# A change to a kernel

A Trainium2 kernel in Tile for eight cores. Each change is traced through the code before it is run; then its result is given, and at the end why.

## The inputs

From the reference program:

~~~python
kernel_name = 'mk_flamingo_gated_d1_seqx_r8_21f7b5'
~~~

The reference program's inputs, by name, type and shape, before any split over the cores:

~~~text
x: bfloat16 [64, 64, 256]
ctx_2048: bfloat16 [64, 64, 256]
g_xattn: bfloat16 [1]
g_ffn: bfloat16 [1]
L0_xattn_Wq: bfloat16 [256, 256]
L0_xattn_Wk: bfloat16 [256, 256]
L0_xattn_Wv: bfloat16 [256, 256]
L0_ffn_w_gate: bfloat16 [1024, 256]
L0_ffn_w_up: bfloat16 [1024, 256]
L0_ffn_w_down: bfloat16 [256, 1024]
~~~

## The kernel

This version passes the check below.

~~~python
import ml_dtypes
import numpy as np
from concourse import mybir
from concourse.kernels.custom_comms.operand import get_peer_info
from concourse.libnrt import ArmIdentity
BF = mybir.dt.bfloat16
F32 = mybir.dt.float32
ALU = mybir.AluOpType
ACT = mybir.ActivationFunctionType
CORES = ("core_a", "core_b", "hbm")
N_ARMS = 128
def input_shard_spec():
    return {
        "x": (CORES, None, None),
        "ctx_2048": (CORES, None, None),
        "L0_ffn_w_gate": (CORES, None),
        "L0_ffn_w_up": (CORES, None),
        "L0_ffn_w_down": (None, CORES),
    }
def _constants():
    p = np.arange(128)
    ones8 = ((p[:, None] // 8) == (np.arange(32)[None, :] % 16)) * 0.125
    back = [(np.arange(128)[:, None] == 32 * r + (p[None, :] // 8)) for r in range(4)]
    masks = ((p[:, None] // 8) % 4) == np.arange(4)[None, :]
    return np.concatenate([ones8, masks, *back], axis=1).astype(ml_dtypes.bfloat16)
def kernel(tc, ins, outs):
    nc = tc.nc
    x_in, c_in, out = ins["x"], ins["ctx_2048"], outs[0]
    groups = [list(range(8))]
    pa_of = {ArmIdentity(k, n=N_ARMS).logical: ArmIdentity(k, n=N_ARMS).pa for k in range(N_ARMS)}
    with (
        tc.sbuf_pool(name="const", bufs=1) as cp,
        tc.sbuf_pool(name="work", bufs=1) as wp,
        tc.psum_pool(name="psB", bufs=8) as psB,
    ):
        def ps(shape, dt, name):
            return psB.tile(shape, dt, tag="B", name=name)
        wall = wp.tile([128, 8, 768], BF, name="wall")
        recv = wp.tile([128, 8, 4, 256], BF, name="recv")
        with tc.collective(replica_groups=groups, shared_outs=[wall[:], recv[:]], sems=4) as cc:
            x = wp.tile([128, 4, 256], BF, name="x")
            ctx = wp.tile([128, 4, 256], BF, name="ctx")
            wq = wp.tile([128, 2, 256], BF, name="wq")
            wkv = wp.tile([128, 2, 2, 256], BF, name="wkv")
            wgu = wp.tile([128, 2, 256], BF, name="wgu")
            wd = wp.tile([128, 2, 128], BF, name="wd")
            cons = cp.tile([128, 36 + 512], BF, name="cons")
            gg = cp.tile([128, 2], BF, name="gg")
            table = nc.inline_tensor(_constants(), name="own_consts")
            xr = x_in[:, :, :].rearrange("(t b) n d -> (b n) t d", b=2)
            cr = c_in[:, :, :].rearrange("(t b) n d -> (b n) t d", b=2)
            nc.scalar.preload_act_table_set("natural_log_exp_and_others")
            nc.sync.dma_start(x[:, 0:2, :], xr[:, 0:2, :])
            nc.scalar.dma_start(wkv[:, 0], ins["L0_xattn_Wk"][:, :].rearrange("(p two) i -> p two i", two=2))
            nc.sync.dma_start(wkv[:, 1], ins["L0_xattn_Wv"][:, :].rearrange("(p two) i -> p two i", two=2))
            nc.scalar.dma_start(ctx[:, 0:2, :], cr[:, 0:2, :])
            nc.sync.dma_start(wq[:], ins["L0_xattn_Wq"][:, :].rearrange("(o p) i -> p o i", p=128))
            nc.sync.dma_start(ctx[:, 2:4, :], cr[:, 2:4, :])
            nc.sync.dma_start(x[:, 2:4, :], xr[:, 2:4, :])
            nc.sync.dma_start(cons[:], table[:])
            nc.sync.dma_start(gg[:, 1:2], ins["g_ffn"][None, :].to_broadcast([128, 1]))
            nc.sync.dma_start(wgu[:, 0, :], ins["L0_ffn_w_gate"][:, :])
            nc.sync.dma_start(wgu[:, 1, :], ins["L0_ffn_w_up"][:, :])
            nc.sync.dma_start(wd[:], ins["L0_ffn_w_down"][:, :].rearrange("(o p) i -> p o i", p=128))
            nc.sync.dma_start(gg[:, 0:1], ins["g_xattn"][None, :].to_broadcast([128, 1]))
            zeros = cp.tile([128, 512], BF, name="zeros")
            nc.vector.memset(zeros[:], 0.0)
            ident = cp.tile([128, 128], BF, name="ident")
            nc.gpsimd.memset(ident[:], 1.0)
            nc.gpsimd.affine_select(out=ident[:], in_=ident[:], pattern=[[-1, 128]], compare_op=ALU.is_equal,
                                    fill=0.0, base=0, channel_multiplier=1)
            ident = ident[:]
            ones8 = cons[:, 0:32]
            back = [cons[:, 36 + r * 128 : 164 + r * 128] for r in range(4)]
            masks = cp.tile([128, 4], F32, name="masks")
            tg = cp.tile([128, 2], F32, name="tg")
            eps = cp.tile([128, 2], F32, name="eps")
            neghalf = cp.tile([128, 1], F32, name="neghalf")
            nc.gpsimd.memset(neghalf[:], -0.5)
            nc.gpsimd.memset(eps[:, 0:1], 1e-6)
            nc.gpsimd.memset(eps[:, 1:2], 1e-5)
            vbt = wp.tile([128, 4, 32, 9], BF, name="vb")
            nc.gpsimd.memset(vbt[:], 1.0)
            nc.gpsimd.tensor_copy(masks[:], cons[:, 32:36])
            steps = {}
            def step(f):
                steps[f.__name__.rstrip("_")] = f
                return f
            def move(eng, dst, src):
                (eng.copy if eng is nc.scalar else eng.tensor_copy)(dst, src)
            def scaled(eng, dst, src, col):
                if eng is nc.scalar:
                    eng.activation(dst, src, ACT.Copy, scale=col)
                else:
                    eng.tensor_scalar(dst, src, col, None, ALU.mult)
            def rsqrt(dst, src, e, tmp):
                nc.scalar.activation(tmp, src, ACT.Ln, bias=eps[:, e : e + 1])
                nc.scalar.activation(dst, tmp, ACT.Exp, scale=-0.5)
            def halves(h):
                return slice(h * 256, (h + 1) * 256)
            P = {}
            @step
            def fill(n):
                for i in range(n):
                    f = ps([128, 512], F32, "fill")
                    nc.tensor.matmul(f[:], zeros[:, 0:128], zeros[:], start=True, stop=True)
            st = wp.tile([128, 4, 6], F32, name="st")
            mv = wp.tile([128, 4, 2], F32, name="mv")
            rs1 = wp.tile([128, 4], F32, name="rs1")
            xn_t = wp.tile([128, 4, 256], BF, name="xn")
            @step
            def bn(h):
                for t in (h * 2, h * 2 + 1):
                    nc.vector.bn_stats(st[:, t, :], x[:, t, :])
                for t in (h * 2, h * 2 + 1):
                    nc.vector.bn_aggr(mv[:, t, :], st[:, t, :])
            @step
            def rs(h):
                hs = slice(h * 2, h * 2 + 2)
                rsqrt(rs1[:, hs], mv[:, hs, 1], 1, rs1[:, hs])
            @step
            def xn(h):
                for t in (h * 2, h * 2 + 1):
                    nc.vector.tensor_scalar(xn_t[:, t, :], x[:, t, :], mv[:, t, 0:1], rs1[:, t : t + 1], ALU.subtract, ALU.mult)
            cTt = wp.tile([128, 2, 512], BF, name="cT")
            xTt = wp.tile([128, 2, 512], BF, name="xT")
            wT = {w: wp.tile([128, 2, 256], BF, name=w + "T") for w in ("wq", "wk", "wv")}
            def transposed(key, blocks):
                P[key] = pt = ps([128, 1024], BF, key)
                for i, b in enumerate(blocks):
                    nc.tensor.transpose(pt[:, i * 128 : (i + 1) * 128], b, ident)
            def token_blocks(src, h):
                return [src[:, t, ib * 128 : (ib + 1) * 128] for ib in range(2) for t in (h * 2, h * 2 + 1)]
            def weight_blocks(src):
                return [src(ob)[:, ib * 128 : (ib + 1) * 128] for ib in range(2) for ob in range(2)]
            def untile(key, dst, eng):
                move(eng, dst, P[key][:, 0:512].rearrange("p (a b) -> p a b", a=2))
            @step
            def tc_(h):
                transposed("tc%d" % h, token_blocks(ctx, h))
            @step
            def tx(h):
                transposed("tx%d" % h, token_blocks(xn_t, h))
            @step
            def cT(h, eng):
                untile("tc%d" % h, cTt[:, :, halves(h)], eng)
            @step
            def xT(h, eng):
                untile("tx%d" % h, xTt[:, :, halves(h)], eng)
            steps["twk"] = lambda: transposed("twk", weight_blocks(lambda ob: wkv[:, ob, 0, :]))
            steps["twv"] = lambda: transposed("twv", weight_blocks(lambda ob: wkv[:, ob, 1, :]))
            steps["twq"] = lambda: transposed("twq", weight_blocks(lambda ob: wq[:, ob, :]))
            steps["wkT"] = lambda eng: untile("twk", wT["wk"][:], eng)
            steps["wvT"] = lambda eng: untile("twv", wT["wv"][:], eng)
            steps["wqT"] = lambda eng: untile("twq", wT["wq"][:], eng)
            steps["tge"] = lambda: nc.scalar.activation(tg[:], gg[:], ACT.Exp, scale=2.0)
            def gate():
                nc.vector.tensor_scalar(tg[:], tg[:], 1.0, None, ALU.add)
                nc.vector.reciprocal(tg[:], tg[:])
                nc.vector.tensor_scalar(tg[:], tg[:], -2.0, 1.0, ALU.mult, ALU.add)
            steps["tg"] = gate
            mine = wp.tile([128, 768], BF, name="mine")
            @step
            def tf():
                P["tf"] = pt = ps([128, 1024], BF, "tffn")
                for wi in range(2):
                    for ib in range(2):
                        nc.tensor.transpose(pt[:, (wi * 2 + ib) * 128 : (wi * 2 + ib + 1) * 128],
                                            wgu[:, wi, ib * 128 : (ib + 1) * 128], ident)
                for o in range(2):
                    nc.tensor.transpose(pt[:, (4 + o) * 128 : (5 + o) * 128], wd[:, o, :], ident)
            @step
            def mi(eng):
                move(eng, mine[:, 0:512], P["tf"][:, 0:512])
                scaled(eng, mine[:, 512:768], P["tf"][:, 512:768], tg[:, 1:2])
            def share_weights():
                cc.remote_dma_broadcast_einops(wall[:], mine[:], remote_sem=cc.sems[0], repeat="R p f -> S p R f")
                cc.wait_inc(cc.sems[0], 16, acquire=[wall[:]])
            steps["wall"] = share_weights
            knt = wp.tile([128, 2, 512], BF, name="kn")
            qnt = wp.tile([128, 2, 512], BF, name="qn")
            qm = wp.tile([128, 2, 4, 512], BF, name="qm")
            raw = wp.tile([128, 2, 2, 512], BF, name="raw")
            sq = wp.tile([128, 2, 2, 512], BF, name="sq")
            lnq = wp.tile([128, 2, 256], F32, name="lnq")
            rstd_t = wp.tile([128, 2, 256], BF, name="rstd")
            for c, name in enumerate("kq"):
                def proj(h, c=c):
                    P[c, h] = p = ps([128, 512], F32, "kq")
                    w, rhs = ((wT["wk"], cTt), (wT["wq"], xTt))[c]
                    for ft in range(2):
                        for ib in range(2):
                            nc.tensor.matmul(p[:, ft * 256 : (ft + 1) * 256], w[:, ib, ft * 128 : (ft + 1) * 128],
                                             rhs[:, ib, halves(h)], start=ib == 0, stop=ib == 1)
                def square(h, c=c):
                    nc.scalar.activation(sq[:, h, c, :], P[c, h][:], ACT.Square)
                def keep(h, eng, c=c):
                    move(eng, raw[:, h, c, :], P[c, h][:])
                def headsums(h, c=c):
                    if c == 0:
                        P["ss", h] = ps([128, 256], F32, "ss")
                    for ft in range(2):
                        r0 = c * 64 + ft * 32
                        nc.tensor.matmul(P["ss", h][r0 : r0 + 32, :], ones8, sq[:, h, c, ft * 256 : (ft + 1) * 256],
                                         start=True, stop=True)
                def spread(h, c=c):
                    P["rb", c, h] = rb = ps([128, 512], F32, "rb")
                    for ft in range(2):
                        nc.tensor.matmul(rb[:, ft * 256 : (ft + 1) * 256], back[c * 2 + ft], rstd_t[:, h, :],
                                         start=True, stop=True)
                def normed(h, c=c):
                    nc.vector.tensor_tensor(
                        (knt, qnt)[c][:, :, halves(h)], raw[:, h, c, :].rearrange("p (f n) -> p f n", f=2),
                        P["rb", c, h][:].rearrange("p (f n) -> p f n", f=2), ALU.mult)
                for suffix, f in zip("psrhbn", (proj, square, keep, headsums, spread, normed)):
                    steps[name + suffix] = f
            @step
            def rstd(h):
                rsqrt(rstd_t[:, h, :], P["ss", h][:], 0, lnq[:, h, :])
            @step
            def m(h, j, eng):
                scaled(eng, qm[:, :, j, halves(h)], qnt[:, :, halves(h)], masks[:, j : j + 1])
            @step
            def pv(h):
                P["pv", h] = p = ps([128, 2, 256], F32, "pv")
                wv = wT["wv"]
                for t in range(2):
                    c0 = h * 256 + t * 128
                    for ib in range(2):
                        nc.tensor.matmul(p[:, t, 0:128], cTt[:, ib, c0 : c0 + 128], wv[:, ib, 0:128],
                                         start=ib == 0, stop=ib == 1)
                    for b in range(2):
                        for ib in range(2):
                            nc.tensor.matmul(p[(1 - b) * 64 : (2 - b) * 64, t, 128:256],
                                             cTt[:, ib, c0 + b * 64 : c0 + b * 64 + 64], wv[:, ib, 128:256],
                                             start=ib == 0, stop=ib == 1)
            @step
            def vb(t, eng):
                scaled(eng, vbt[:, t, :, 0:8], P["pv", t // 2][:, t % 2, :].rearrange("p (h d) -> p h d", d=8), tg[:, 0:1])
            ex = wp.tile([128, 4, 4, 4, 2, 64], BF, name="ex")
            on = wp.tile([128, 4, 256], BF, name="on")
            x2 = wp.tile([128, 4, 256], BF, name="x2")
            rec = wp.tile([128, 4, 32], F32, name="rec")
            @step
            def S(t, g):
                P["s", t, g] = sp = ps([128, 512], F32, "s")
                for ft in range(2):
                    for b in range(2):
                        tok = slice(t * 128 + b * 64, t * 128 + b * 64 + 64)
                        r = (b + ft) % 2
                        nc.tensor.matmul(
                            sp[r * 64 : (r + 1) * 64, :].rearrange("p (j f n) -> p j f n", j=4, f=2)[:, :, ft, :],
                            knt[g * 32 : (g + 1) * 32, ft, tok], qm[g * 32 : (g + 1) * 32, ft, :, tok],
                            start=True, stop=True)
            @step
            def E(t, g):
                nc.scalar.activation(ex[:, t, g].rearrange("p j f n -> p (j f n)"), P["s", t, g][:], ACT.Exp, scale=8.0**-0.5)
            @step
            def M(t, g):
                if g == 0:
                    P["po", t] = [ps([128, 16, 9], F32, "po") for _ in range(2)]
                for j in range(4):
                    for ft in range(2):
                        i = g * 4 + j
                        for b in range(2):
                            r = (b + ft) % 2
                            rows = slice(r * 64, (r + 1) * 64)
                            nc.tensor.matmul(P["po", t][ft][b * 64 : (b + 1) * 64, i, :], ex[rows, t, g, j, ft, :],
                                             vbt[rows, t, ft * 16 + i, :], start=True, stop=True)
            @step
            def pr(t):
                for ft in range(2):
                    nc.vector.reciprocal(rec[:, t, ft * 16 : (ft + 1) * 16], P["po", t][ft][:, :, 8])
            @step
            def pn(t):
                for ft in range(2):
                    nc.vector.tensor_tensor(
                        on[:, t, ft * 128 : (ft + 1) * 128].rearrange("p (h d) -> p h d", d=8), P["po", t][ft][:, :, 0:8],
                        rec[:, t, ft * 16 : (ft + 1) * 16].unsqueeze(2).to_broadcast([128, 16, 8]), ALU.mult)
            steps["px"] = lambda t: nc.vector.tensor_tensor(x2[:, t, :], on[:, t, :], x[:, t, :], ALU.add)
            xmt = wp.tile([128, 4, 256], BF, name="xm")
            xn2 = wp.tile([128, 2, 512], BF, name="xn2")
            hid = wp.tile([128, 8, 512], BF, name="hid")
            res = wp.tile([128, 4, 256], BF, name="res")
            st2 = wp.tile([128, 4, 6], F32, name="st2")
            mv2 = wp.tile([128, 4, 2], F32, name="mv2")
            rs2 = wp.tile([128, 4], F32, name="rs2")
            act = wp.tile([128, 4, 2, 512], BF, name="act")
            steps["pb"] = lambda t: nc.vector.bn_stats(st2[:, t, :], x2[:, t, :])
            steps["pa"] = lambda t: nc.vector.bn_aggr(mv2[:, t, :], st2[:, t, :])
            steps["pe"] = lambda t: nc.vector.tensor_scalar(rs2[:, t : t + 1], mv2[:, t, 1:2], 1e-5, None, ALU.add)
            steps["pw"] = lambda t: nc.gpsimd.tensor_tensor(rs2[:, t : t + 1], rs2[:, t : t + 1], neghalf[:], ALU.pow)
            steps["xm"] = lambda t: nc.vector.tensor_scalar(
                xmt[:, t, :], x2[:, t, :], mv2[:, t, 0:1], rs2[:, t : t + 1], ALU.subtract, ALU.mult)
            @step
            def tm(t):
                P["tm", t] = pt = ps([128, 2, 128], BF, "tm")
                for ib in range(2):
                    nc.tensor.transpose(pt[:, ib, :], xmt[:, t, ib * 128 : (ib + 1) * 128], ident)
            steps["xt"] = lambda t: nc.vector.tensor_copy(xn2[:, :, t * 128 : (t + 1) * 128], P["tm", t][:])
            steps["tab"] = lambda: nc.scalar.preload_act_table_set("silu_and_others")
            for c, name in enumerate("GU"):
                def hidden(t, r, c=c):
                    P["gu", c, t, r] = p = ps([128, 512], F32, "gu")
                    for k in range(4):
                        for ib in range(2):
                            c0 = c * 256 + ib * 128
                            nc.tensor.matmul(p[:, k * 128 : (k + 1) * 128], wall[:, r * 4 + k, c0 : c0 + 128],
                                             xn2[:, ib, t * 128 : (t + 1) * 128], start=ib == 0, stop=ib == 1)
                steps[name] = hidden
            steps["L"] = lambda t, r: nc.scalar.activation(act[:, t, r, :], P["gu", 0, t, r][:], ACT.Silu)
            steps["H"] = lambda t, r: nc.vector.tensor_tensor(
                hid[:, r * 4 : r * 4 + 4, t * 128 : (t + 1) * 128], P["gu", 1, t, r][:].rearrange("p (k n) -> p k n", k=4),
                act[:, t, r, :].rearrange("p (k n) -> p k n", k=4), ALU.mult)
            @step
            def O(t):
                P["o", t] = p = ps([128, 256], F32, "pd")
                for o in range(8):
                    nc.tensor.matmul(p[:], hid[:, o, t * 128 : (t + 1) * 128], wall[:, o, 512:768], start=o == 0, stop=o == 7)
            steps["R"] = lambda t: nc.vector.tensor_tensor(res[:, t, :], P["o", t][:], x2[:, t, :], ALU.add)
            steps["send"] = lambda *tiles: send(1 + max(0, tiles[-1] - 1), list(tiles))
            orr = out[:, :, :].rearrange("(r t b) n d -> (b n) r t d", r=8, b=2)
            first = [True]
            def send(sem, tiles):
                hs = slice(tiles[0], tiles[-1] + 1)
                for arm in tc.SwitchCoreId([mybir.EngineType.Pool, mybir.EngineType.SP], n=N_ARMS):
                    rank = arm.logical % 8
                    if rank != 0:
                        peer = get_peer_info(arm.pa, pa_of[arm.logical - rank])
                        cc.remote_dma(
                            recv[:, rank, hs, :], res[:, hs, :], remote_sem=cc.sems[sem],
                            pid=peer.peer_pid, routing_id=peer.peer_routing_id, dma_engine_mask=peer.peer_dma_mask)
                    else:
                        total = sum(
                            bin(get_peer_info(pa_of[arm.logical + r], arm.pa).peer_dma_mask).count("1") for r in range(1, 8))
                        cc.wait_inc(cc.sems[sem], total, acquire=[recv[:, :, hs, :]])
                        nc.sync.dma_start(orr[:, 0, hs, :], res[:, hs, :])
                        for t in tiles:
                            nc.sync.dma_start(orr[:, 1:8, t, :], recv[:, 1:8, t, :])
            V, A = nc.vector, nc.scalar
            E = mybir.EngineType
            order = """
                fill:6 bn0 twk rs0 tc0 wkT.A xn0 cT0.A twq tc1 tx0 wqT.V bn1 twv cT1.A xT0.V rs1 wvT.V kp0 xn1 qp0 ks0
                tx1 qs0 xT1.V tge kh0 qh0 qr0.V kr0.A kp1 tg rstd0 qp1 qb0 ks1 qn0 m02.V m01.V kh1 qs1 m03.V kb0 qh1
                m00.V pv0 tf kn0 qr1.A rstd1 qb1 vb0.A vb1.A S00 E00 kr1.V S01 qn1 S03 S02 kb1 mi.V m12.V E01 kn1 E02
                S12 M00 E03 m10.V M01 S11 S10 S13 M02 m13.V M03 pr0 pv1 m11.V E11 pn0 px0 E10 vb3.V E12 E13 pb0 S23 M10
                S20 pa0 M11 S21 vb2.A S22 pe0 E20 pw0 E21 M12 M13 pr1 S31 S30 E22 pn1 E23 xm0 M20 S32 wall M21 tm0 px1
                M22 E30 pb1 E31 xt0 pa1 M23 S33 pr2 pe1 pn2 M30 G01 px2 pw1 E32 M31 G00 E33 U01 pb2 M32 tab xm1 pa2 tm1
                pe2 xt1 M33 U00 pw2 pr3 L01 G10 xm2 L00 pn3 tm2 px3 G11 xt2 pb3 pa3 pe3 L10 U10 G20 G21 U20 H01 U11 pw3
                H00 L11 xm3 tm3 O0 H10 L20 H20 xt3 H11 G30 L21 R0 U21 L30 G31 L31 H21 U30 U31 O1 H30 O2 H31 R1 send01 R2
                send2 O3 R3 send3
            """
            with tc.manual_schedule(engines={E.PE, E.Activation, E.DVE}):
                for step in order.split():
                    name, _, where = step.partition(".")
                    name, _, cols = name.partition(":")
                    head = name.rstrip("0123456789")
                    idx = [int(c) for c in name[len(head) :]]
                    args = idx + ([{"V": V, "A": A}[where]] if where else []) + ([int(cols)] if cols else [])
                    steps[head](*args)
~~~

## The check

Each version is built for the chip and then run in the instruction-level simulator with its race detector on. The run must end, and the outputs must be finite and agree with the reference within bounds. A version can fail by a data race, a semaphore race, a deadlock, NaN or inf, wrong values, a read of memory that it has not written, or a refusal by the build. The simulator fills memory that was never written with NaN and refuses most reads of bytes that still belong to an earlier tile. Tile gives a tile its slot at its first write; tiles of one tag take their slots in the order in which the code first writes them, while other ready work may be reordered; a deadlock over slots is found when the kernel is built.

## Change 1, to the kernel above

~~~diff
--- before.py
+++ after.py
@@ -21,8 +21,10 @@
     p = np.arange(128)
     ones8 = ((p[:, None] // 8) == (np.arange(32)[None, :] % 16)) * 0.125
     back = [(np.arange(128)[:, None] == 32 * r + (p[None, :] // 8)) for r in range(4)]
+    half = (p[:, None] // 64 == np.arange(128)[None, :] // 64) * 1.0
+    eye2 = (p[:, None] % 64) == np.arange(64)[None, :]
     masks = ((p[:, None] // 8) % 4) == np.arange(4)[None, :]
-    return np.concatenate([ones8, masks, *back], axis=1).astype(ml_dtypes.bfloat16)
+    return np.concatenate([ones8, masks, *back, half, eye2], axis=1).astype(ml_dtypes.bfloat16)
 def kernel(tc, ins, outs):
     nc = tc.nc
     x_in, c_in, out = ins["x"], ins["ctx_2048"], outs[0]
@@ -44,7 +46,7 @@
             wkv = wp.tile([128, 2, 2, 256], BF, name="wkv")
             wgu = wp.tile([128, 2, 256], BF, name="wgu")
             wd = wp.tile([128, 2, 128], BF, name="wd")
-            cons = cp.tile([128, 36 + 512], BF, name="cons")
+            cons = cp.tile([128, 36 + 512 + 192], BF, name="cons")
             gg = cp.tile([128, 2], BF, name="gg")
             table = nc.inline_tensor(_constants(), name="own_consts")
             xr = x_in[:, :, :].rearrange("(t b) n d -> (b n) t d", b=2)
@@ -57,12 +59,13 @@
             nc.sync.dma_start(wq[:], ins["L0_xattn_Wq"][:, :].rearrange("(o p) i -> p o i", p=128))
             nc.sync.dma_start(ctx[:, 2:4, :], cr[:, 2:4, :])
             nc.sync.dma_start(x[:, 2:4, :], xr[:, 2:4, :])
-            nc.sync.dma_start(cons[:], table[:])
+            nc.sync.dma_start(cons[:, 0:548], table[:, 0:548])
             nc.sync.dma_start(gg[:, 1:2], ins["g_ffn"][None, :].to_broadcast([128, 1]))
             nc.sync.dma_start(wgu[:, 0, :], ins["L0_ffn_w_gate"][:, :])
             nc.sync.dma_start(wgu[:, 1, :], ins["L0_ffn_w_up"][:, :])
             nc.sync.dma_start(wd[:], ins["L0_ffn_w_down"][:, :].rearrange("(o p) i -> p o i", p=128))
             nc.sync.dma_start(gg[:, 0:1], ins["g_xattn"][None, :].to_broadcast([128, 1]))
+            nc.sync.dma_start(cons[:, 548:740], table[:, 548:740])
             zeros = cp.tile([128, 512], BF, name="zeros")
             nc.vector.memset(zeros[:], 0.0)
             ident = cp.tile([128, 128], BF, name="ident")
@@ -71,14 +74,24 @@
                                     fill=0.0, base=0, channel_multiplier=1)
             ident = ident[:]
             ones8 = cons[:, 0:32]
+            batch_ones = [cons[:, 548 + b * 64 : 612 + b * 64] for b in range(2)]
+            eye2 = cons[:, 676:740]
+            ones_col = cp.tile([128, 1], BF, name="ones_col")
+            nc.gpsimd.memset(ones_col[:], 1.0)
+            ones_col = ones_col[:]
+            eps2 = cp.tile([128, 1], F32, name="eps2")
+            nc.gpsimd.memset(eps2[:], 1e-5)
             back = [cons[:, 36 + r * 128 : 164 + r * 128] for r in range(4)]
             masks = cp.tile([128, 4], F32, name="masks")
             tg = cp.tile([128, 2], F32, name="tg")
-            eps = cp.tile([128, 2], F32, name="eps")
+            eps = cp.tile([128, 1], F32, name="eps")
             neghalf = cp.tile([128, 1], F32, name="neghalf")
             nc.gpsimd.memset(neghalf[:], -0.5)
-            nc.gpsimd.memset(eps[:, 0:1], 1e-6)
-            nc.gpsimd.memset(eps[:, 1:2], 1e-5)
+            nc.gpsimd.memset(eps[0:64, :], 1e-6)
+            nc.gpsimd.memset(eps[64:128, :], 1e-11)
+            epsvar = cp.tile([128, 64], BF, name="epsvar")
+            nc.gpsimd.memset(epsvar[:], 1e-6 / 256)
+            epsvar = epsvar[:]
             vbt = wp.tile([128, 4, 32, 9], BF, name="vb")
             nc.gpsimd.memset(vbt[:], 1.0)
             nc.gpsimd.tensor_copy(masks[:], cons[:, 32:36])
@@ -94,7 +107,7 @@
                 else:
                     eng.tensor_scalar(dst, src, col, None, ALU.mult)
             def rsqrt(dst, src, e, tmp):
-                nc.scalar.activation(tmp, src, ACT.Ln, bias=eps[:, e : e + 1])
+                nc.scalar.activation(tmp, src, ACT.Ln, bias=e)
                 nc.scalar.activation(dst, tmp, ACT.Exp, scale=-0.5)
             def halves(h):
                 return slice(h * 256, (h + 1) * 256)
@@ -106,8 +119,7 @@
                     nc.tensor.matmul(f[:], zeros[:, 0:128], zeros[:], start=True, stop=True)
             st = wp.tile([128, 4, 6], F32, name="st")
             mv = wp.tile([128, 4, 2], F32, name="mv")
-            rs1 = wp.tile([128, 4], F32, name="rs1")
-            xn_t = wp.tile([128, 4, 256], BF, name="xn")
+            xc_t = wp.tile([128, 4, 256], BF, name="xc")
             @step
             def bn(h):
                 for t in (h * 2, h * 2 + 1):
@@ -115,13 +127,9 @@
                 for t in (h * 2, h * 2 + 1):
                     nc.vector.bn_aggr(mv[:, t, :], st[:, t, :])
             @step
-            def rs(h):
-                hs = slice(h * 2, h * 2 + 2)
-                rsqrt(rs1[:, hs], mv[:, hs, 1], 1, rs1[:, hs])
-            @step
             def xn(h):
                 for t in (h * 2, h * 2 + 1):
-                    nc.vector.tensor_scalar(xn_t[:, t, :], x[:, t, :], mv[:, t, 0:1], rs1[:, t : t + 1], ALU.subtract, ALU.mult)
+                    nc.vector.tensor_scalar(xc_t[:, t, :], x[:, t, :], mv[:, t, 0:1], None, ALU.subtract)
             cTt = wp.tile([128, 2, 512], BF, name="cT")
             xTt = wp.tile([128, 2, 512], BF, name="xT")
             wT = {w: wp.tile([128, 2, 256], BF, name=w + "T") for w in ("wq", "wk", "wv")}
@@ -140,13 +148,20 @@
                 transposed("tc%d" % h, token_blocks(ctx, h))
             @step
             def tx(h):
-                transposed("tx%d" % h, token_blocks(xn_t, h))
+                transposed("tx%d" % h, token_blocks(xc_t, h))
             @step
             def cT(h, eng):
                 untile("tc%d" % h, cTt[:, :, halves(h)], eng)
             @step
             def xT(h, eng):
                 untile("tx%d" % h, xTt[:, :, halves(h)], eng)
+            xsq = wp.tile([128, 2, 512], BF, name="xsq")
+            @step
+            def xq(h, eng):
+                if eng is nc.scalar:
+                    eng.activation(xsq[:, :, halves(h)], xTt[:, :, halves(h)], ACT.Square)
+                else:
+                    eng.tensor_tensor(xsq[:, :, halves(h)], xTt[:, :, halves(h)], xTt[:, :, halves(h)], ALU.mult)
             steps["twk"] = lambda: transposed("twk", weight_blocks(lambda ob: wkv[:, ob, 0, :]))
             steps["twv"] = lambda: transposed("twv", weight_blocks(lambda ob: wkv[:, ob, 1, :]))
             steps["twq"] = lambda: transposed("twq", weight_blocks(lambda ob: wq[:, ob, :]))
@@ -197,12 +212,17 @@
                 def keep(h, eng, c=c):
                     move(eng, raw[:, h, c, :], P[c, h][:])
                 def headsums(h, c=c):
-                    if c == 0:
+                    if ("ss", h) not in P:
                         P["ss", h] = ps([128, 256], F32, "ss")
+                    ss = P["ss", h]
+                    if c == 1:
+                        for ib in range(2):
+                            nc.tensor.matmul(ss[64:128, :], epsvar, xsq[:, ib, halves(h)], start=ib == 0, stop=False,
+                                             skip_group_check=True)
                     for ft in range(2):
                         r0 = c * 64 + ft * 32
-                        nc.tensor.matmul(P["ss", h][r0 : r0 + 32, :], ones8, sq[:, h, c, ft * 256 : (ft + 1) * 256],
-                                         start=True, stop=True)
+                        nc.tensor.matmul(ss[r0 : r0 + 32, :], ones8, sq[:, h, c, ft * 256 : (ft + 1) * 256],
+                                         start=c == 0, stop=True, skip_group_check=True)
                 def spread(h, c=c):
                     P["rb", c, h] = rb = ps([128, 512], F32, "rb")
                     for ft in range(2):
@@ -216,7 +236,7 @@
                     steps[name + suffix] = f
             @step
             def rstd(h):
-                rsqrt(rstd_t[:, h, :], P["ss", h][:], 0, lnq[:, h, :])
+                rsqrt(rstd_t[:, h, :], P["ss", h][:], eps[:], lnq[:, h, :])
             @step
             def m(h, j, eng):
                 scaled(eng, qm[:, :, j, halves(h)], qnt[:, :, halves(h)], masks[:, j : j + 1])
@@ -243,7 +263,9 @@
             rec = wp.tile([128, 4, 32], F32, name="rec")
             @step
             def S(t, g):
-                P["s", t, g] = sp = ps([128, 512], F32, "s")
+                P["s", t, g] = ps([128, 512], F32, "s")
+                scores_into(P["s", t, g], t, g)
+            def scores_into(sp, t, g):
                 for ft in range(2):
                     for b in range(2):
                         tok = slice(t * 128 + b * 64, t * 128 + b * 64 + 64)
@@ -251,7 +273,7 @@
                         nc.tensor.matmul(
                             sp[r * 64 : (r + 1) * 64, :].rearrange("p (j f n) -> p j f n", j=4, f=2)[:, :, ft, :],
                             knt[g * 32 : (g + 1) * 32, ft, tok], qm[g * 32 : (g + 1) * 32, ft, :, tok],
-                            start=True, stop=True)
+                            start=True, stop=True, skip_group_check=True)
             @step
             def E(t, g):
                 nc.scalar.activation(ex[:, t, g].rearrange("p j f n -> p (j f n)"), P["s", t, g][:], ACT.Exp, scale=8.0**-0.5)
@@ -259,6 +281,8 @@
             def M(t, g):
                 if g == 0:
                     P["po", t] = [ps([128, 16, 9], F32, "po") for _ in range(2)]
+                attend(t, g)
+            def attend(t, g):
                 for j in range(4):
                     for ft in range(2):
                         i = g * 4 + j
@@ -294,20 +318,24 @@
                 xmt[:, t, :], x2[:, t, :], mv2[:, t, 0:1], rs2[:, t : t + 1], ALU.subtract, ALU.mult)
             @step
             def tm(t):
-                P["tm", t] = pt = ps([128, 2, 128], BF, "tm")
+                P["tm", t] = ps([128, 2, 128], BF, "tm")
+                flip(t)
+            def flip(t):
                 for ib in range(2):
-                    nc.tensor.transpose(pt[:, ib, :], xmt[:, t, ib * 128 : (ib + 1) * 128], ident)
+                    nc.tensor.transpose(P["tm", t][:, ib, :], xmt[:, t, ib * 128 : (ib + 1) * 128], ident)
             steps["xt"] = lambda t: nc.vector.tensor_copy(xn2[:, :, t * 128 : (t + 1) * 128], P["tm", t][:])
             steps["tab"] = lambda: nc.scalar.preload_act_table_set("silu_and_others")
+            def hidden(t, r, c):
+                for k in range(4):
+                    for ib in range(2):
+                        c0 = c * 256 + ib * 128
+                        nc.tensor.matmul(P["gu", c, t, r][:, k * 128 : (k + 1) * 128], wall[:, r * 4 + k, c0 : c0 + 128],
+                                         xn2[:, ib, t * 128 : (t + 1) * 128], start=ib == 0, stop=ib == 1)
             for c, name in enumerate("GU"):
-                def hidden(t, r, c=c):
-                    P["gu", c, t, r] = p = ps([128, 512], F32, "gu")
-                    for k in range(4):
-                        for ib in range(2):
-                            c0 = c * 256 + ib * 128
-                            nc.tensor.matmul(p[:, k * 128 : (k + 1) * 128], wall[:, r * 4 + k, c0 : c0 + 128],
-                                             xn2[:, ib, t * 128 : (t + 1) * 128], start=ib == 0, stop=ib == 1)
-                steps[name] = hidden
+                def new_hidden(t, r, c=c):
+                    P["gu", c, t, r] = ps([128, 512], F32, "gu")
+                    hidden(t, r, c)
+                steps[name] = new_hidden
             steps["L"] = lambda t, r: nc.scalar.activation(act[:, t, r, :], P["gu", 0, t, r][:], ACT.Silu)
             steps["H"] = lambda t, r: nc.vector.tensor_tensor(
                 hid[:, r * 4 : r * 4 + 4, t * 128 : (t + 1) * 128], P["gu", 1, t, r][:].rearrange("p (k n) -> p k n", k=4),
@@ -319,6 +347,79 @@
                     nc.tensor.matmul(p[:], hid[:, o, t * 128 : (t + 1) * 128], wall[:, o, 512:768], start=o == 0, stop=o == 7)
             steps["R"] = lambda t: nc.vector.tensor_tensor(res[:, t, :], P["o", t][:], x2[:, t, :], ALU.add)
             steps["send"] = lambda *tiles: send(1 + max(0, tiles[-1] - 1), list(tiles))
+            out_of = wp.tile([128, 2, 128], BF, name="out_of")
+            most = wp.tile([1, 2], F32, name="low")
+            flag = wp.tile([1, 2], mybir.dt.int32, name="flag")
+            @step
+            def fg(h):
+                r = rec[:, h * 2 : h * 2 + 2, :].rearrange("p t i -> p (t i)")
+                nc.gpsimd.tensor_scalar(out_of[:, h, 0:64], r, 1e25, None, ALU.is_gt)
+                nc.gpsimd.tensor_scalar(out_of[:, h, 64:128], r, 1e-25, None, ALU.is_lt)
+            @step
+            def fp(h):
+                P["out", h] = p = ps([128, 128], F32, "outc")
+                nc.tensor.matmul(p[0:1, :], ones_col, out_of[:, h, :], start=True, stop=True)
+            @step
+            def fd(h):
+                nc.vector.tensor_reduce(most[0:1, h : h + 1], P["out", h][0:1, :], mybir.AxisListType.X, ALU.max)
+                nc.vector.tensor_scalar(flag[0:1, h : h + 1], most[0:1, h : h + 1], 0.5, None, ALU.is_gt)
+            @step
+            def fl(h):
+                P["bad", h] = nc.values_load(
+                    flag[0:1, h : h + 1], min_val=0, max_val=1,
+                    engines=(mybir.EngineType.PE, mybir.EngineType.Activation, mybir.EngineType.DVE))
+            mx = wp.tile([128, 8], F32, name="mx")
+            diag = wp.tile([128, 4, 2, 64], BF, name="diag")
+            shift = wp.tile([128, 512], F32, name="shift")
+            shifted = wp.tile([128, 512], F32, name="shifted")
+            def softmax_true_max(t, g, p0, p1):
+                rows = slice(g * 32, (g + 1) * 32)
+                for b in range(2):
+                    tok = slice(t * 128 + b * 64, t * 128 + b * 64 + 64)
+                    for j in range(4):
+                        for ft in range(2):
+                            c0 = (j * 2 + ft) * 64
+                            nc.tensor.matmul(p0[b * 64 : (b + 1) * 64, c0 : c0 + 64], qm[rows, ft, j, tok], knt[rows, ft, tok],
+                                             start=True, stop=True, skip_group_check=True)
+                nc.vector.tensor_reduce(mx[:], p0[:].rearrange("p (i m) -> p i m", i=8), mybir.AxisListType.X, ALU.max)
+                nc.vector.tensor_tensor(
+                    diag[:].rearrange("p j f n -> p (j f) n"), eye2.unsqueeze(1).to_broadcast([128, 8, 64]),
+                    mx[:].unsqueeze(2).to_broadcast([128, 8, 64]), ALU.mult)
+                for b in range(2):
+                    for ft in range(2):
+                        r = (b + ft) % 2
+                        nc.tensor.matmul(p1[r * 64 : (r + 1) * 64, :].rearrange("p (j f n) -> p j f n", j=4, f=2)[:, :, ft, :],
+                                         batch_ones[b], diag[:, :, ft, :], start=True, stop=True, skip_group_check=True)
+                nc.vector.tensor_copy(shift[:], p1[:])
+                scores_into(p0, t, g)
+                nc.vector.tensor_tensor(shifted[:], p0[:], shift[:], ALU.subtract)
+                nc.scalar.activation(ex[:, t, g].rearrange("p j f n -> p (j f n)"), shifted[:], ACT.Exp, scale=8.0**-0.5)
+            @step
+            def guard(h):
+                with tc.If(P["bad", h] > 0):
+                    p0, p1 = ps([128, 512], F32, "p0"), ps([128, 512], F32, "p1")
+                    for t in (h * 2, h * 2 + 1):
+                        for g in range(4):
+                            softmax_true_max(t, g, p0, p1)
+                    for t in (h * 2, h * 2 + 1):
+                        P["po", t] = [p[:, 0:144].rearrange("p (i d) -> p i d", d=9) for p in (p0, p1)]
+                        for g in range(4):
+                            attend(t, g)
+                        for k in ("pr", "pn", "px", "pb", "pa"):
+                            steps[k](t)
+                        rsqrt(rs2[:, t : t + 1], mv2[:, t, 1:2], eps2[:], rs2[:, t : t + 1])
+                        steps["xm"](t)
+                        P["tm", t] = ps([128, 2, 128], BF, "tm")
+                        flip(t)
+                        steps["xt"](t)
+                    nc.scalar.preload_act_table_set("silu_and_others")
+                    for t in (h * 2, h * 2 + 1):
+                        for r in range(2):
+                            for c, p in enumerate((p0, p1)):
+                                P["gu", c, t, r] = p
+                                hidden(t, r, c)
+                            steps["L"](t, r)
+                            steps["H"](t, r)
             orr = out[:, :, :].rearrange("(r t b) n d -> (b n) r t d", r=8, b=2)
             first = [True]
             def send(sem, tiles):
@@ -340,15 +441,15 @@
             V, A = nc.vector, nc.scalar
             E = mybir.EngineType
             order = """
-                fill:6 bn0 twk rs0 tc0 wkT.A xn0 cT0.A twq tc1 tx0 wqT.V bn1 twv cT1.A xT0.V rs1 wvT.V kp0 xn1 qp0 ks0
-                tx1 qs0 xT1.V tge kh0 qh0 qr0.V kr0.A kp1 tg rstd0 qp1 qb0 ks1 qn0 m02.V m01.V kh1 qs1 m03.V kb0 qh1
-                m00.V pv0 tf kn0 qr1.A rstd1 qb1 vb0.A vb1.A S00 E00 kr1.V S01 qn1 S03 S02 kb1 mi.V m12.V E01 kn1 E02
-                S12 M00 E03 m10.V M01 S11 S10 S13 M02 m13.V M03 pr0 pv1 m11.V E11 pn0 px0 E10 vb3.V E12 E13 pb0 S23 M10
-                S20 pa0 M11 S21 vb2.A S22 pe0 E20 pw0 E21 M12 M13 pr1 S31 S30 E22 pn1 E23 xm0 M20 S32 wall M21 tm0 px1
-                M22 E30 pb1 E31 xt0 pa1 M23 S33 pr2 pe1 pn2 M30 G01 px2 pw1 E32 M31 G00 E33 U01 pb2 M32 tab xm1 pa2 tm1
-                pe2 xt1 M33 U00 pw2 pr3 L01 G10 xm2 L00 pn3 tm2 px3 G11 xt2 pb3 pa3 pe3 L10 U10 G20 G21 U20 H01 U11 pw3
-                H00 L11 xm3 tm3 O0 H10 L20 H20 xt3 H11 G30 L21 R0 U21 L30 G31 L31 H21 U30 U31 O1 H30 O2 H31 R1 send01 R2
-                send2 O3 R3 send3
+                fill:6 twk tc0 bn0 wkT.A xn0 twq tx0 tc1 cT0.V xT0.A kp0 wqT.V bn1 ks0 qp0 twv qs0 kh0 xn1 kr0.A tx1 tge
+                xq0.V qh0 cT1.V kp1 xT1.V xq1.V rstd0 ks1 qp1 qr0.V tg qs1 qb0 kb0 wvT.A kh1 qn0 qh1 kn0 m02.A m01.V pv0
+                m00.V m03.V rstd1 S11 S00 qr1.V kr1.V qb1 E11 S01 S02 E00 qn1 S03 vb0.V S10 S12 kb1 E02 E01 m10.V E10
+                E03 tf pv1 M00 m13.A m11.V mi.V M01 S13 m12.V kn1 M02 M03 vb1.V E12 pr0 S21 S30 E13 pn0 E21 M10 px0
+                vb2.A M11 M12 M13 pb0 pr1 pa0 pe0 S23 S20 S31 E20 S22 E23 E22 S32 E30 E31 E32 pn1 M20 vb3.V M21 pw0 px1
+                M22 xm0 pb1 M23 tm0 S33 wall M30 pr2 fg0 xt0 fp0 M31 pa1 pn2 G00 pe1 pw1 M32 G01 px2 E33 M33 pb2 pa2 xm1
+                pe2 U00 pr3 tm1 pw2 U01 xt1 tab G11 pn3 G10 fg1 xm2 px3 L00 L01 pb3 tm2 fp1 U10 pa3 xt2 pe3 pw3 fd0 L11
+                U11 G20 H00 L10 G21 xm3 H10 tm3 U20 H11 xt3 U21 fl0 G30 L20 H01 guard0 O1 fd1 L21 O0 G31 L30 U30 U31 H20
+                H21 R1 R0 send01 fl1 L31 H30 H31 guard1 O3 R3 send3 O2 R2 send2
             """
             with tc.manual_schedule(engines={E.PE, E.Activation, E.DVE}):
                 for step in order.split():
~~~

### Trace

1. The hunks, in order.
- `_constants` appends `half` (128 columns) and `eye2` (64). `cons` grows to 740 columns and is loaded by two DMAs, 0:548 and 548:740.
- New small tiles: `ones_col`, `eps2`, `epsvar`. `eps` becomes [128,1].
- `rs` goes. `xn` only subtracts the mean. `xq` squares `xTt` into `xsq`.
- `headsums` for q adds two `epsvar` matmuls into `ss[64:128]`.
- `scores_into`, `attend`, `flip` and `hidden` are split out of their allocators.
- `fg`, `fp`, `fd`, `fl` and `guard` are new. They use tag B tiles "outc", p0, p1 and "tm", under `tc.If`.
- The order is rewritten, with sends 01, 3, 2.

2. Constants. 32+4+512 = 548, and 128+64 more makes 740. `batch_ones` takes 548:612 and 612:676; `eye2` takes 676:740. The two DMAs write disjoint columns. Growth in SBUF is a few KiB per partition.

3. Does the algebra hold without `rs1`? Before, q was W(x−m)·r with r² = 1/(var+1e-5), normalised by mean(q²)+1e-6. Dividing r out gives mean(q²) + 1e-6·var + 1e-11. `epsvar` holds 1e-6/256, and two matmuls of 128 rows sum 256 squares, giving 1e-6·var. `eps[64:128, :]` holds 1e-11 and rows 0:64 keep 1e-6 for k. The form is exact up to bf16 rounding.

4. PSUM bits of `ss`. `kh` writes rows 0:32 and 32:64 with `start=True`. `qh` writes 64:128 with start at ib=0, accumulates ib=1, then adds `ones8` at rows 64 and 96 with `start=c == 0`, which is False. The Trainium skill's PSUM page states that `first_mm` clears the bank only on the quadrants written, and that a matmul without it adds where the bit is set. Quadrants 2 and 3 are set over all 256 columns by `epsvar`, so the additions accumulate. Quadrants 0 and 1 are untouched.

5. Who writes `xsq` first? `xq0.V` stands before `qh0`, and `xq1.V` before `qh1`. `xT0.A` and `xT1.V` precede those. `rstd0` follows kh0 and qh0; `rstd1` follows kh1 and qh1. All 128 rows of `ss` are written before Ln reads them.

6. The rest of the order. Every consumer is listed after its producers: m10, m11, m13 and m12 and kn1 come before S21; vb0 before M00; vb1 before M10; vb2 before M20; vb3 before M30; E33 before M33. `mi.V` follows tf and tg. `wall` follows mi and precedes G00. fg0 follows pr0 and pr1; fg1 follows pr2 and pr3. `tab` follows E33, the last Exp outside the guards.

7. Can the eight B slots cycle? Early: twk, tc0, twq, tx0, tc1, kp0, qp0, twv make eight, but wkT, cT0, wqT and xT0 need none of the later tiles, so ss0 gets a slot. Middle, at S13: pv0, S12, kb1, tf, pv1 and the two po0 tiles may be held, with S13 the eighth, while mi.V has its inputs already. Around S22: pv1, S30, two po1, S23, S31, S22 are seven after E20. At U01: two po3, out0, G00, G01, U00, tm1, U01 make eight; xt1 frees one before G11, and pn3 frees two before G10. At U10: out0, U00, U01, G11, G10, tm2, out1, U10 make eight; xt2 and fd0 free two before U11. No allocation needs a ninth.

8. Slots at `guard0`. Readers still to come are fd1 (out1), L21 (G21), H20 and H21 (U20, U21) and L30 (G30): five. L20 and H01 have just released G20 and U01. p0 and p1 make seven and the inner "tm" eight. The second inner "tm" needs the first back; `steps["xt"](t)` reads it inside the same block, so it is returned there. At `guard1` H31, R1 and R0 have read everything, so none is held.

9. The guard overwrites Python entries `P["po", t]`, `P["gu", c, t, r]` and `P["tm", t]` whether or not the branch is taken. Would a later step read the wrong tile? Before guard0 stand L00, L01, L10, L11 and H00, H01, H10, H11; before guard1 stand L20, L21, L30, L31 and H20, H21, H30, H31. pr, pn and xt are also done. After the guards only O, R and the sends use these tokens, and none of them reads those entries. A skipped branch leaves nothing unwritten.

10. The flag. `fg` compares SBUF `rec` on GpSimd; no PSUM operand. `fp` gives one row of 128 sums, and `fd` reads row 0 only, which was written. `fd` writes both `most` and the int32 `flag` element before `fl` loads it. For moderate scores the softmax sum lies far from 1e±25, so the flag is 0 and the branch should be skipped. fl0 and fl1 load to PE, Activation and DVE, and the guard body issues only on those three.

11. The branch body must still build. `shifted` takes p0 from PSUM and `shift` from SBUF, so one PSUM input. Views `p[:, 0:144]` hold 16×9. `mx` is written before `diag` is built from it. Ln and Exp run before `preload_act_table_set("silu_and_others")`, so both paths leave Silu active for L21.

12. Sends. Indices give semaphores 1 for tiles 0 and 1, 3 for tile 3, 2 for tile 2: distinct. R1 and R0 precede send01, R3 precedes send3, R2 precedes send2. Every core uses the same order, so rank 0 waiting on 3 before 2 meets senders in that order.

13. Weighing. No fault was found. The riskiest new access is the inner "tm" tile in guard0, which takes the eighth slot; H01 and L20 before the guard, and the inner `xt`, close it. How the builder handles slots inside `tc.If` is not printed, and is the remaining doubt. The forecast is that the version builds, skips both guards and agrees with the reference.

Verdict before the run: it passes the check (chance of passing: 82 in 100).

### Result

The version deadlocked.

~~~text
concourse.bass_interp.DeadlockException: Deadlock detected!
Tile p0_939 (needed by I-938, BassTileConditionalBlock from kernel.py::399) is waiting for a slot of tag 'B' of pool 'psB' (bufs=8); only 5 of that tag's slots are held (by gu_881, gu_895, gu_906, gu_927, outc_843), but this control-flow block can't start until as many are free as its body uses.
If the tiles on a line above must be live at the same time, raise bufs= for their tag or give some of them another tag.
Core 0, ins I-1403, InstMatmult from kernel.py::347 deadlocked waiting for instruction I-1383, InstTensorTensor from kernel.py::340 to complete in instruction I-1403
Core 0, ins I-1403, InstMatmult from kernel.py::347 deadlocked waiting for instruction I-1326, InstMatmult from kernel.py::325 to start in instruction I-1403
Core 0, ins I-1403, InstMatmult from kernel.py::347 deadlocked waiting for instruction I-938, BassTileConditionalBlock from kernel.py::399 to start in instruction I-1403
Core 0, ins I-1404, InstMatmult from kernel.py::347 deadlocked waiting for instruction I-1383, InstTensorTensor from kernel.py::340 to complete in instruction I-1404
Core 0, ins I-1404, InstMatmult from kernel.py::347 deadlocked waiting for instruction I-1403, InstMatmult from kernel.py::347 to start in instruction I-1404
Core 0, ins I-1404, InstMatmult from kernel.py::347 deadlocked waiting for instruction I-1326, InstMatmult from kernel.py::325 to start in instruction I-1404
Core 0, ins I-1405, InstMatmult from kernel.py::347 deadlocked waiting for instruction I-1404, InstMatmult from kernel.py::347 to start in instruction I-1405
Core 0, ins I-1406, InstMatmult from kernel.py::347 deadlocked waiting for instruction I-138
~~~

## Trying a fix

The message says the conditional block cannot start until as many tag B slots are free as its body uses. Five are held, `outc_843` and four `gu` tiles, so three are free. Counted from the order, these are likely out1, G21, U20, U21 and G30 at `guard0`. Their readers `fd1`, `L21`, `H20`, `H21` and `L30` follow `guard0` on DVE and Activation, so none can release them first. The body takes p0, p1 and, through `P["tm", t] = ps([128, 2, 128], BF, "tm")` inside the loop over two tiles, two "tm" tiles: four. Five and four make nine. Step 8 let the inner `xt` return a slot, but the block can't start until as many are free as its body uses. The repair must bring the body to three; one shared "tm" tile does so in both guards and leaves the order alone.

~~~diff
--- before.py
+++ after.py
@@ -399,4 +399,5 @@
                 with tc.If(P["bad", h] > 0):
                     p0, p1 = ps([128, 512], F32, "p0"), ps([128, 512], F32, "p1")
+                    flipped = ps([128, 2, 128], BF, "tm")
                     for t in (h * 2, h * 2 + 1):
                         for g in range(4):
@@ -410,5 +411,5 @@
                         rsqrt(rs2[:, t : t + 1], mv2[:, t, 1:2], eps2[:], rs2[:, t : t + 1])
                         steps["xm"](t)
-                        P["tm", t] = ps([128, 2, 128], BF, "tm")
+                        P["tm", t] = flipped
                         flip(t)
                         steps["xt"](t)
~~~

The body now uses three tiles beside the five held, exactly eight, and `guard1` meets no held tile. Inside a guard, the second `flip` must wait for the first `xt` to read the shared tile; that read stands earlier in program order, so Tile orders it without a cycle. The count leaves no spare slot, and a later fault in the branch or its activation tables could have been hidden by the deadlock, but none is visible in the code. Chance of passing: 85 in 100.

The patched version passed the check.

The run confirms that a body of three tag B tiles fits at `guard0`. The patch cures the fault for the check, and both guards and the order stay. Sharing the tile makes the second `flip` wait for the first `xt` inside a taken branch. In the listed DVE order it already came after it: the `xm` that the second `flip` reads stands behind that `xt`. The flag is likely 0, so the run need not have tested that body's values. By count, `fd1` before `guard0` would also fit, untried: four held and four in the body make eight, so bringing the body to three was not the only repair.

## Why change 1 failed

The message gives the deciding rule: this control-flow block starts only when as many slots of the tag are free as its body uses. A slot that the body itself returns does not lower that demand. Before the change no `tc.If` stood in the kernel, so each tag B tile waited for one slot alone, and readers listed before it could free that slot in time.

On a chip. The build stops while the instructions are being ordered, so no program exists and nothing reaches a chip.

The trace in hindsight. Step 8 went wrong. It counted the five held tiles correctly, then wrote "The second inner "tm" needs the first back" and let `steps["xt"](t)` return that slot inside the block. This assumed that a `tc.If` only takes its slots one tile at a time, as straight-line code does, with no count of its whole body before it starts.

The printed code showed both numbers: two `ps` calls for p0 and p1, an inner `ps` call on a two-trip loop, and `fd1`, `L21`, `H20`, `H21` and `L30` all listed after `guard0`. The threshold itself is stated by the message.

Step 7's "No allocation needs a ninth" considered single tiles and never a block. Step 13 named this tile as the riskiest and left the builder's slot handling open as the doubt, but took the tile's own risk as closed by "H01 and L20 before the guard, and the inner `xt`". The count for guard1, no tile held, stands, and the patched version passed with it. Step 1 also listed "outc" among the tiles under `tc.If`; `fp` allocates it outside the block, which is why it counts as held and not as part of the body.

When a conditional block in a `tc.manual_schedule` region takes slots of a shared tag, count every tile of that tag first written in the body, loop trips included, and compare that with the slots free at its place in the order, leaving as held each tile with a reader that stands after the block on a listed engine the block uses, or that depends on work that does.
